# A change to a kernel

A Trainium2 kernel in raw Bass. Each change is traced through the code before it is run; then its result is given, and at the end why.

## The inputs

The reference program's inputs, by name, type and shape:

~~~text
x: float32 [128, 64, 1024]
itok_B_0_7: int32 [128]
itok_B_2182_4065: int32 [128]
itok_B_78_3631: int32 [128]
_lenS: int32 [128]
L0_cond_W_sess: float32 [8, 64, 128]
L0_cond_b_sess: float32 [8, 128]
L0_cond_W2: float32 [128, 64]
L0_cond_b2: float32 [64]
L1_cond_log_dt: float32 [64]
L1_cond_C: float32 [64, 64, 2]
L1_cond_log_A_real: float32 [64, 64]
L1_cond_A_imag: float32 [64, 64]
L1_cond_D: float32 [64]
~~~

## The kernel

This version passes the check below. Parts that the changes do not touch are left out, as marked.

~~~python
import math
from contextlib import ExitStack
import concourse.bass as bass
from concourse import mybir
ALU = mybir.AluOpType
ACT = mybir.ActivationFunctionType
AX_X = mybir.AxisListType.X
F32 = mybir.dt.float32
F16 = mybir.dt.float16
I32 = mybir.dt.int32
P = 128
SCALE = 256.0
UNSCALE = 1.0 / (SCALE * SCALE)
MAGIC = 12582912.0
TWO_PI_PARTS = (6.28125, 0.0019353071795864769)
LN2_PARTS = (0.693359375, -2.12194440054691e-04)
PI_BELOW = 3.1415925
def build_cond_residual(
    nc: bass.Bass,
    x: bass.AP,
    session_ids: bass.AP,
    seq_lens: bass.AP,
# ... lines 23 to 34 left out
):
    B, H, T = x.shape
    S, _, HID = W_sess.shape
    N = A_imag.shape[1]
    assert B == P and HID == P and 2 * H == P and 2 * N == P
    HALF = T // 2
    PAIRS = B // 2
    NB = T // P
    CHUNK = 256
    CHUNKS = T // CHUNK
    PER = CHUNK // P
    TA = TB = 16
    BASES = (1, 4, 16, 64, 256)
    assert TA * TB == CHUNK and HALF == 512 and CHUNKS == 4 and PER == 2
    KROW = CHUNK + P
    S_SCALE = 16.0
    C_SCALE = SCALE * SCALE / S_SCALE
    x1_dram = nc.dram_tensor("x1_scratch", (H, B, T), F32).ap()
    k_dram = nc.dram_tensor("k_bounce", (H, CHUNK), F32).ap()
    k_scratch = nc.dram_tensor("k_halves", (2, H, KROW), F16)
    halves_dram = k_scratch.ap()
    NX = 8
    NW = 12
    XS = 12
    XO = XS - NX
    NS = 4
    NT = 4
    KG = 4
    HG = H // KG
    AHEAD = 3
    with ExitStack() as ctx:
        def sb(name, shape, dt):
            return ctx.enter_context(nc.sbuf_tensor(name, shape, dt))
        def sem(name):
            return ctx.enter_context(nc.semaphore(name))
        psum = ctx.enter_context(nc.psum_tensor("psum", [P, 8, HALF], F32))
# ... lines 71 to 105 left out
        tab_k = sb("tab_k", [P, 5, H], F32)
        pow_c = sb("pow_c", [P, 4, 4, H], F32)
        pow_s = sb("pow_s", [P, 4, 4, H], F32)
        pow_t = sb("pow_t", [P, 4, H], F32)
        near_c = sb("near_c", [P, H, TB + 1], F32)
        near_s = sb("near_s", [P, H, TB + 1], F32)
        far_c = sb("far_c", [P, H, TA], F32)
        far_s = sb("far_s", [P, H, TA], F32)
        outer = sb("outer", [P, H, TA], F32)
        far_u = sb("far_u", [P, H, 2, TA], F32)
        far_v = sb("far_v", [P, H, 2, TA], F32)
# ... lines 117 to 127 left out
        d_col = sb("d_col", [H, 1], F32)
        xt = sb("xt", [P, XS, T], F32)
        xs = sb("xs", [P, NS, 2, T], F16)
        hid = sb("hid", [P, 2, 2, T], F32)
        tmp = sb("tmp", [P, T], F32)
        toep = sb("toep", [P, NT, 2, CHUNK], F16)
        gen = sb("gen", [P, 2, 2, CHUNK], F32)
        gen_t = sb("gen_t", [P, 2, CHUNK], F32)
        out_tab = sb("out_tab", [P, 2, 2, CHUNK], F16)
        in_tab = sb("in_tab", [P, 2, 2, PER, P], F16)
        turn_tab = sb("turn_tab", [P, 2, 2, P], F16)
        state = sb("state", [P, CHUNKS - 1, 2, B], F16)
        u_hi = xs[:, 0, :, :].rearrange("p s (k b) -> p s k b", b=P)
        u_lo = xs[:, 1, :, :].rearrange("p s (k b) -> p s k b", b=P)
        s_ids = sem("s_ids")
        s_lens = sem("s_lens")
        s_par = sem("s_par")
        s_wraw = sem("s_wraw")
        s_small = sem("s_small")
        s_bs = sem("s_bs")
        s_iota = sem("s_iota")
        s_ones = sem("s_ones")
        s_idsf = sem("s_idsf")
        s_idsmm = sem("s_idsmm")
        s_whi = sem("s_whi")
        s_ident0 = sem("s_ident0")
        s_ident = sem("s_ident")
        s_chain = sem("s_chain")
        s_onehot = sem("s_onehot")
        s_biasmm = sem("s_biasmm")
        s_bias = sem("s_bias")
        s_zeros = sem("s_zeros")
        s_offset = sem("s_offset")
        s_scale = sem("s_scale")
        s_wsplit = sem("s_wsplit")
        s_par2 = sem("s_par2")
        s_parT = sem("s_parT")
        s_tables = sem("s_tables")
        s_abs2 = sem("s_abs2")
        s_re = sem("s_re")
        s_inv = sem("s_inv")
        s_pool = sem("s_pool")
        s_parC = sem("s_parC")
        s_trig = sem("s_trig")
        s_gmat = sem("s_gmat")
        s_kmm = sem("s_kmm")
        s_kraw = sem("s_kraw")
        s_kbounce = sem("s_kbounce")
        s_krow = sem("s_krow")
        s_ksplit = sem("s_ksplit")
        s_kstored = sem("s_kstored")
        x_loaded = [sem(f"x_loaded{n}") for n in range(XS)]
        w_loaded = [sem(f"w_loaded{n}") for n in range(NW)]
        x1_stored = [sem(f"x1_stored{n}") for n in range(XS)]
        hi_by_act = sem("hi_by_act")
        hi_by_dve = sem("hi_by_dve")
        x_split = sem("x_split")
        h_ready = sem("h_ready")
        gelu_done = sem("gelu_done")
        o_ready = sem("o_ready")
        x1_ready = sem("x1_ready")
        t_loaded = [sem(f"t_loaded{n}") for n in range(NT)]
        c_loaded = [sem(f"c_loaded{n}") for n in range(NX)]
        out_stored = [sem(f"out_stored{n}") for n in range(NX)]
        c_last = sem("c_last")
        turned = sem("turned")
        u_hi_done = sem("u_hi_done")
        u_split = sem("u_split")
        conv_done = sem("conv_done")
        y_scaled = sem("y_scaled")
        out_ready = sem("out_ready")
        mask_ready = sem("mask_ready")
        gen_parts = sem("gen_parts")
        gen_made = sem("gen_made")
        gen_turned = sem("gen_turned")
        in_hi_done = sem("in_hi_done")
        in_split = sem("in_split")
        out_hi_done = sem("out_hi_done")
        out_split = sem("out_split")
        turn_made = sem("turn_made")
        state_made = sem("state_made")
        state_hi_done = sem("state_hi_done")
        state_split = sem("state_split")
        act_passed = sem("act_passed")
        pool_passed = sem("pool_passed")
        dve_passed = sem("dve_passed")
        tmp_done = sem("tmp_done")
        def hid_banks(s, j):
            at = 2 * (s % 2) if j == 0 else 4
            return psum[:, at:at + 2, :]
        mlp_banks = psum[:, 6:8, :]
        def flat(banks):
            return banks.rearrange("p a n -> p (a n)")
        def turn_bank(q):
            return psum[:, q, :]
        def y_bank(h, half):
            return psum[:, 2 + 2 * (h % 2) + half, :]
        def state_bank(c):
            at = 0 if c < 2 else B
            return psum[:, 6 if c == 0 else 7, at:at + B]
        in_bank = psum[:, 6, 0:CHUNK]
        mask = iota_t[:]
        small_col = {}
        def sm(name):
            if name not in small_col:
                small_col[name] = len(small_col)
            return small[:, small_col[name], :]
        kpsum = psum[:, 6, 0:HG * TB].rearrange("p (h b) -> p h b", b=TB)
        TRIG_PAIR = 8
        K_PAIR = 40
        SPLIT_PAIR = 46
        TOEP_PAIR = 54
        SHARE_PAIR = 40
        CSTEPS = H // NX
        EARLY = 2
        def parts_of(h):
            return 5 if h == 0 else 6 if h < EARLY else 2 if h < PARTED else 1
        PARTED = 5
        def by_dve(p):
            return p >= SHARE_PAIR and p % 2 == 1
        def act_halves(p):
            return p + 1 if p < SHARE_PAIR else SHARE_PAIR + (p - SHARE_PAIR) // 2 + 1
        def dve_halves(p):
            return (p - SHARE_PAIR) // 2 + 1
        def stored(p):
            return x1_stored[p % XS], 32 * (p // XS + 1)
        def load_rows(queue, h, begin, end):
            queue.dma_start(xt[begin:end, XO + h, :], x1_dram[h, begin:end, :]).then_inc(c_loaded[h], 16)
        block = ctx.enter_context(nc.Block())
        @block.sync
        def _(sp):
            for n, src in enumerate((channel_counts, session_ids, seq_lens)):
                sp.dma_start(ids_i[:, n, :], src.rearrange("(a b) -> a b", a=1)).then_inc(s_ids, 16)
            def load_x(p):
                sp.dma_start(xt[:, p % XS, :], x[2 * p:2 * p + 2].rearrange("b c t -> (b c) t")).then_inc(x_loaded[p % XS], 16)
            def store_x1(p):
                for j in range(2):
                    sp.dma_start(x1_dram[:, 2 * p + j:2 * p + j + 1, :].rearrange("c b t -> (c b) t"),
                                 xt[j * H:(j + 1) * H, p % XS, :]).then_inc(x1_stored[p % XS], 16)
            w_flat = w_tab[:].rearrange("p s h d -> p (s h d)")
            def offsets(at, n):
                _, values = nc.values_load_multi_w_load_instructions(
                    w_offset[0:1, 1, at:at + n], engines=[mybir.EngineType.SP],
                    min_val=0, max_val=(S - 1) * 2 * HID,
                    skip_runtime_bounds_check_because="w_offset is clamped to the table where it is made")
                return values
            def load_w(p, at):
                sp.dma_start(w_second[H:P, p % NW, :, :].rearrange("p h d -> p (h d)"),
                             w_flat[:, bass.ds(at, 2 * HID)]).then_inc(w_loaded[p % NW], 16)
            def stage1():
                for p in range(PAIRS):
                    if p % NX == 1 and p + NW - 1 < PAIRS:
                        at = offsets(p + NW - 1, min(NX, PAIRS - (p + NW - 1)))
                    if p == TRIG_PAIR:
                        store_zeros()
                    if p == K_PAIR + 2:
                        store_turned()
                    if p == K_PAIR + 4:
                        load_turned()
                    sp.wait_ge(x1_ready, 2 * p + 2)
                    if PAIRS - 4 <= p < PAIRS - 2:
                        for h in range(EARLY):
                            copy_rows(h, p)
                    store_x1(p)
                    q = p + XS - 2
                    if p >= 2 and q < PAIRS:
                        sp.wait_ge(*stored(q - XS))
                        load_x(q)
                    if p >= 1 and p + NW - 1 < PAIRS:
                        load_w(p + NW - 1, at[(p - 1) % NX])
                    if p == SPLIT_PAIR:
                        store_kernel()
                    if TOEP_PAIR <= p < TOEP_PAIR + NT:
                        if p == TOEP_PAIR:
                            sp.wait_ge(s_kstored, 64)
                        load_toeplitz(p - TOEP_PAIR, p - TOEP_PAIR)
                    if p == PAIRS - 3:
                        for n in range(PAIRS - NX, PAIRS - 4):
                            sp.wait_ge(*stored(n))
                        for h in range(EARLY):
                            load_rows(sp, h, 2 * (PAIRS - NX), 2 * (PAIRS - 4))
                    if p == PAIRS - 1:
                        for h in range(EARLY + 1, PARTED):
                            load_rows(sp, h, 0, 2 * (PAIRS - NX))
            def store_turned():
                sp.wait_ge(s_kraw, 1)
                for g in range(KG):
                    sp.dma_start(k_dram[g * HG:(g + 1) * HG].rearrange("h (a b) -> a h b", b=TB),
                                 k_raw[g * 32:g * 32 + TA]).then_inc(s_kbounce, 16)
            def load_turned():
                sp.wait_ge(s_kbounce, 16 * KG)
                sp.dma_start(k_rows[:], k_dram).then_inc(s_krow, 16)
            def store_kernel():
                sp.wait_ge(s_ksplit, 1)
                for half, src in enumerate((k_hi, k_lo)):
                    sp.dma_start(halves_dram[half, :, 0:CHUNK], src[:]).then_inc(s_kstored, 16)
            def store_zeros():
                sp.wait_ge(s_zeros, 1)
                for half in range(2):
                    sp.dma_start(halves_dram[half, :, CHUNK:KROW], zeros16[:]).then_inc(s_kstored, 16)
            def load_toeplitz(h, slot):
                row = halves_dram[:, bass.ds(h, 1), :]
                sp.dma_start(toep[:, slot % NT, :, :], bass.AP(k_scratch, row.offset, [[1, P], [H * KROW, 2], [1, CHUNK]])
                             ).then_inc(t_loaded[slot % NT], 16)
            def copy_rows(h, p):
                sp.dma_start(xt[2 * p:2 * p + 2, XO + h, :], xt[h:H + h + 1:H, p % XS, :]).then_inc(c_loaded[h], 16)
            load_x(0)
            for ap, src in ((par[:, 0:N], log_A_real), (par[:, N:2 * N], A_imag),
                            (par[:, 2 * N:4 * N], C.rearrange("h n z -> h (n z)")), (ex[:, 0, :], log_dt.partition_broadcast(P))):
                sp.dma_start(ap, src).then_inc(s_par, 16)
            load_x(1)
            sp.wait_ge(s_offset, 1)
            at = offsets(0, NX)
            load_x(2)
            sp.dma_start(w2_sb[:], W2).then_inc(s_small, 16)
            sp.wait_ge(s_wsplit, 1)
            load_w(0, at[0])
            for j in range(2):
                sp.dma_start(b2_col[j * H:(j + 1) * H, :], b2.rearrange("(s a) -> s a", a=1)).then_inc(s_small, 16)
            load_w(1, at[1])
            sp.dma_start(d_col[:], D.rearrange("(s a) -> s a", a=1)).then_inc(s_small, 16)
            load_w(2, at[2])
            for p in range(3, NX):
                load_x(p)
                load_w(p, at[p])
            sp.dma_start(len_i[:], conv_lens.rearrange("(b a) -> b a", a=1)).then_inc(s_lens, 16)
            at = offsets(NX, NW - NX)
            for p in range(NX, NW):
                load_x(p)
                load_w(p, at[p - NX])
            stage1()
            def load_channel(h, slot):
                sp.dma_start(xt[:, XO + slot, :], x1_dram[bass.ds(h, 1)].rearrange("a b t -> (a b) t")).then_inc(c_loaded[slot], 16)
            def store_out(h, slot):
                sp.dma_start(out[:, bass.ds(h, 1), :].rearrange("b a t -> (b a) t"), xt[:, XO + slot, :]).then_inc(out_stored[slot], 16)
            def stage2_step(i, first, last):
                for s in range(NX):
                    h = i * NX + s
                    if last and s == NX - 1:
                        for half in range(2):
                            sp.wait_ge(out_ready, 2 * h + 1 + half)
                            cols = slice(half * HALF, (half + 1) * HALF)
                            sp.dma_start(out[:, h, cols], xt[:, XO + s, cols]).then_inc(out_stored[s], 16)
                    else:
                        sp.wait_ge(out_ready, 2 * h + 2)
                        store_out(h, s)
                    if not (last and s > 0) and not (first and s == 0):
                        nxt = (s + NX - 1) % NX
                        sp.wait_ge(out_stored[nxt], 16 * (i + (1 if s > 0 else 0)))
                        load_channel(h + NX - 1, nxt)
                    if not (last and s + NT >= NX):
                        load_toeplitz(h + NT, s)
            for p in range(PAIRS - 4, PAIRS):
                sp.wait_ge(*stored(p))
            for h in range(EARLY, PARTED):
                load_rows(sp, h, 2 * (PAIRS - NX), 2 * PAIRS)
            for h in range(PARTED, NX):
                load_channel(h, h)
            stage2_step(0, True, False)
            with sp.Fori(1, CSTEPS - 1) as i:
                stage2_step(i, False, False)
            stage2_step(CSTEPS - 1, False, True)
            for s in range(NX):
                sp.wait_ge(out_stored[s], 16 * (CSTEPS + (1 if s == NX - 1 else 0)))
        @block.gpsimd
        def _(pool):
            nc.gpsimd.iota(iota_t[:], pattern=[[1, T]], base=0, channel_multiplier=0,
                           allow_small_or_imprecise_dtypes=True).then_inc(s_iota, 1)
            for n, base in enumerate(BASES):
                nc.gpsimd.memset(times[:, n:n + 1], float(base)).then_inc(s_iota, 1)
            nc.gpsimd.iota(part_index[:], pattern=[[0, 1]], base=0, channel_multiplier=1,
                           allow_small_or_imprecise_dtypes=True).then_inc(s_iota, 1)
            nc.gpsimd.memset(ident[:], 0.0).then_inc(s_ident0, 1)
            pool.wait_ge(s_ident0, 1)
            nc.gpsimd.affine_select(out=ident[:], in_=ident[:], compare_op=ALU.not_equal, fill=1.0, base=0,
                                    pattern=[[-1, P]], channel_multiplier=1).then_inc(s_ident, 1)
            done = [0]
            def link(ins):
                done[0] += 1
                ins.then_inc(s_pool, 1)
                pool.wait_ge(s_pool, done[0])
            mul = lambda o, a, b: nc.gpsimd.tensor_tensor(o, a, b, ALU.mult)
            add = lambda o, a, b: nc.gpsimd.tensor_tensor(o, a, b, ALU.add)
            sub = lambda o, a, b: nc.gpsimd.tensor_tensor(o, a, b, ALU.subtract)
            line = lambda o, a, m, c: nc.gpsimd.tensor_scalar(o, a, m, c, ALU.mult, ALU.add)
            shifted = lambda o, a, c, m: nc.gpsimd.tensor_scalar(o, a, c, m, ALU.add, ALU.mult)
            scaled = lambda o, a, m: nc.gpsimd.tensor_scalar(o, a, m, 1.0, ALU.mult, ALU.mult)
            pool.wait_ge(s_parC, 1)
            pool.wait_ge(s_par, 64)
            link(scaled(ex[:, 1, :], parT[:, 0, :], 1.0))
            v = ex[:]
            k = expo[:, 0:2, :]
            acc = expo[:, 2:4, :]
            link(line(k, v, 1.0 / math.log(2.0), MAGIC))
            link(shifted(k, k, -MAGIC, 1.0))
            for part in LN2_PARTS:
                link(scaled(acc, k, -part))
                link(add(v, v, acc))
            link(line(acc, v, 1.0 / math.factorial(7), 1.0 / math.factorial(6)))
            for n in range(5, -1, -1):
                link(mul(acc, acc, v))
                link(shifted(acc, acc, 1.0 / math.factorial(n), 1.0))
            link(shifted(v.bitcast(I32), k, 127.0, float(1 << 23)))
            link(mul(ex[:], acc, v))
            dt, rate = ex[:, 0, :], ex[:, 1, :]
            a_im, c_re, c_im = parT[:, 1, :], parT[:, 2, :], parT[:, 3, :]
            mul(sm("im"), a_im, dt)
            scaled(sm("a_re"), rate, -1.0)
            mul(sm("aim2"), a_im, a_im)
            link(mul(sm("abs2"), rate, rate))
            add(sm("abs2"), sm("abs2"), sm("aim2")).then_inc(s_abs2, 1)
            mul(sm("re"), sm("a_re"), dt).then_inc(s_re, 1)
            pool.wait_ge(s_re, 1)
            def over_times(v):
                return (v.unsqueeze(1).to_broadcast([P, 5, H]), times[:].unsqueeze(2).to_broadcast([P, 5, H]))
            mul(tab_re[:], *over_times(sm("re")))
            link(mul(tab_im[:], *over_times(sm("im"))))
            link(line(tab_k[:], tab_im[:], 1.0 / (2.0 * math.pi), MAGIC))
            link(nc.gpsimd.tensor_scalar(tab_k[:], tab_k[:], -MAGIC, -TWO_PI_PARTS[0], ALU.add, ALU.mult))
            link(add(tab_im[:], tab_im[:], tab_k[:]))
            link(scaled(tab_k[:], tab_k[:], TWO_PI_PARTS[1] / TWO_PI_PARTS[0]))
            link(add(tab_im[:], tab_im[:], tab_k[:]))
            nc.gpsimd.tensor_scalar(tab_im[:], tab_im[:], PI_BELOW, -PI_BELOW, ALU.min, ALU.max).then_inc(s_tables, 1)
            scaled(ident2[:], ident[:, 0:N], 1.0)
            nc.gpsimd.memset(pow_c[:, :, 3, :], 1.0)
            link(nc.gpsimd.memset(pow_s[:, :, 3, :], 0.0))
            link(add(ident2[:], ident2[:], ident[:, N:P]))
            pool.wait_ge(s_trig, 4)
            scaled(sm("sin"), tab_im[:, 0, :], 1.0)
            link(mul(tab_c[:], tab_c[:], tab_c[:]))
            link(scaled(sm("sin2"), tab_c[:, 0, :], 1.0))
            mul(tab_im[:], tab_im[:], tab_re[:])
            link(line(tab_c[:], tab_c[:], -2.0, 1.0))
            link(mul(tab_c[:], tab_c[:], tab_re[:]))
            one_c, one_s = tab_c[:, 0:4, :], tab_im[:, 0:4, :]
            scaled(pow_c[:, :, 2, :], one_c, 1.0)
            link(scaled(pow_s[:, :, 2, :], one_s, 1.0))
            for k in (1, 0):
                less_c, less_s = pow_c[:, :, k + 1, :], pow_s[:, :, k + 1, :]
                mul(pow_c[:, :, k, :], less_c, one_c)
                mul(pow_t[:], less_s, one_s)
                link(mul(pow_s[:, :, k, :], less_s, one_c))
                link(sub(pow_c[:, :, k, :], pow_c[:, :, k, :], pow_t[:]))
                link(mul(pow_t[:], less_c, one_s))
                link(add(pow_s[:, :, k, :], pow_s[:, :, k, :], pow_t[:]))
            def spread(dst_c, dst_s, base):
                shape = [P, H // 4, 4, 4]
                quarters = [slice(q * (H // 4), (q + 1) * (H // 4)) for q in range(4)]
                by_low = lambda t, hs: t[:, base, :, hs].rearrange("p k h -> p h k").unsqueeze(2).to_broadcast(shape)
                by_high = lambda t, hs: t[:, base + 1, :, hs].rearrange("p k h -> p h k").unsqueeze(3).to_broadcast(shape)
                split = lambda t, hs: t[:, hs].rearrange("p h (x y) -> p h x y", y=4)
                for a, b, dst, join in ((pow_c, pow_s, dst_c, sub), (pow_s, pow_c, dst_s, add)):
                    for hs in quarters:
                        mul(split(dst, hs), by_low(a, hs), by_high(pow_c, hs))
                        ins = mul(split(outer, hs), by_low(b, hs), by_high(pow_s, hs))
                    link(ins)
                    for hs in quarters:
                        ins = join(dst[:, hs], dst[:, hs], outer[:, hs])
                    link(ins)
            def in_quarters(op, *operands):
                for q in range(4):
                    ins = op(*(v[:, q * (H // 4):(q + 1) * (H // 4)] for v in operands))
                return ins
            def by_halves(dst, top, bottom, sign):
                link(in_quarters(lambda o, a: scaled(o, a, 1.0), dst[0:N], top[0:N]))
                link(in_quarters(lambda o, a: scaled(o, a, sign), dst[N:P], bottom[N:P]))
            spread(near_c[:, :, 1:], near_s[:, :, 1:], 0)
            scaled(near_c[:, :, 0], tab_c[:, 2, :], 1.0)
            link(scaled(near_s[:, :, 0], tab_im[:, 2, :], 1.0))
            by_halves(emat[:], near_c[:, :, 1:], near_s[:, :, 1:], 1.0)
            spread(far_c[:], far_s[:], 2)
            pool.wait_ge(s_inv, 1)
            link(mul(sm("em1"), sm("inv_t"), sm("t_step")))
            line(sm("cos"), sm("sin2"), -2.0, 1.0)
            link(line(sm("exp"), sm("em1"), 2.0, 1.0))
            mul(sm("er"), sm("em1"), sm("cos"))
            link(mul(sm("ei"), sm("exp"), sm("sin")))
            sub(sm("er"), sm("er"), sm("sin2"))
            link(scaled(sm("ei"), sm("ei"), 0.5))
            scaled(sm("inv"), sm("inv"), 4.0)
            mul(sm("zr"), sm("er"), sm("a_re"))
            mul(sm("zr2"), sm("ei"), a_im)
            mul(sm("zi"), sm("ei"), sm("a_re"))
            link(mul(sm("zi2"), sm("er"), a_im))
            add(sm("zr"), sm("zr"), sm("zr2"))
            link(sub(sm("zi"), sm("zi"), sm("zi2")))
            mul(sm("zr"), sm("zr"), sm("inv"))
            link(mul(sm("zi"), sm("zi"), sm("inv")))
            mul(sm("er"), c_re, sm("zr"))
            mul(sm("zr2"), c_im, sm("zi"))
            mul(sm("ei"), c_re, sm("zi"))
            link(mul(sm("zi2"), c_im, sm("zr")))
            sub(sm("er"), sm("er"), sm("zr2"))
            link(add(sm("ei"), sm("ei"), sm("zi2")))
            negated = lambda o, a, m: nc.gpsimd.tensor_scalar(o, a, m, -1.0, ALU.mult, ALU.mult)
            scaled(sm("p_top"), sm("er"), is_top[:, 0:1])
            negated(sm("q_top"), sm("ei"), is_top[:, 0:1])
            negated(sm("gp"), sm("ei"), is_bottom[:, 0:1])
            link(negated(sm("gq"), sm("er"), is_bottom[:, 0:1]))
            add(sm("gp"), sm("gp"), sm("p_top"))
            link(add(sm("gq"), sm("gq"), sm("q_top")))
            per_mode = lambda t: sm(t).unsqueeze(2).to_broadcast([P, H, TA])
            for dst, first, second, join in ((far_u[:, :, 0, :], "gp", "gq", add), (far_v[:, :, 0, :], "gq", "gp", sub)):
                in_quarters(mul, dst, far_c[:], per_mode(first))
                link(in_quarters(mul, outer[:], far_s[:], per_mode(second)))
                ins = in_quarters(join, dst, dst, outer[:])
                if join is add:
                    ins.then_inc(s_gmat, 1)
                    pool.wait_ge(s_gmat, 1)
                else:
                    link(ins)
            by_halves(far_u[:, :, 1, :], far_c[:], far_s[:], 1.0)
            link(in_quarters(lambda o, a: scaled(o, a, -1.0), far_v[0:N, :, 1, :], far_s[0:N]))
            link(in_quarters(lambda o, a: scaled(o, a, 1.0), far_v[N:P, :, 1, :], far_c[N:P]))
            whole_c, whole_s = tab_c[:, 4, :], tab_im[:, 4, :]
            scaled(turn_c[:, 0, :], whole_c, is_top[:, 0:1])
            scaled(turn_t[:, 0, :], whole_s, is_bottom[:, 0:1])
            scaled(turn_c[:, 1, :], whole_s, is_top[:, 0:1])
            link(scaled(turn_t[:, 1, :], whole_c, is_bottom[:, 0:1]))
            sub(turn_c[:, 0, :], turn_c[:, 0, :], turn_t[:, 0, :])
            link(add(turn_c[:, 1, :], turn_c[:, 1, :], turn_t[:, 1, :]))
            link(scaled(turn_c[:], turn_c[:], C_SCALE))
            link(scaled(turn_hl[:, :, 0, :].rearrange("p h k -> p k h"), turn_c[:], 1.0))
            link(scaled(turn_t[:], turn_hl[:, :, 0, :].rearrange("p h k -> p k h"), 1.0))
            link(sub(turn_hl[:, :, 1, :].rearrange("p h k -> p k h"), turn_c[:], turn_t[:]))
            pool.wait_ge(s_small, 64)
            pool.wait_ge(s_krow, 16)
            last = k_rows[:, CHUNK - 1:CHUNK]
            link(line(d_col[:], d_col[:], 1.0, 1.0))
            link(add(last, last, d_col[:]))
            link(scaled(k_rows[:], k_rows[:], SCALE))
            link(scaled(k_hi[:], k_rows[:], 1.0))
            sub(k_lo[:], k_rows[:], k_hi[:]).then_inc(s_ksplit, 1)
            def make_tables(i, s, first):
                h = i * NX + s
                at = s % 2
                shape = [P, 2, TA, TB]
                def near(t):
                    row = t[:, bass.ds(h, 1), 0:TB]
                    return bass.AP(row.tensor, row.offset, [row.ap[0], [1, 2], [0, TA], [1, TB]])
                far = lambda t: t[:, bass.ds(h, 1), :, :].rearrange("p a w x -> p (a w) x").unsqueeze(3).to_broadcast(shape)
                square = lambda t: t.rearrange("p w (x y) -> p w x y", y=TB)
                if not (first and s < 2):
                    pool.wait_ge(gen_turned, h - 1)
                    pool.wait_ge(out_split, h - 1)
                if not (first and s == 0):
                    pool.wait_ge(gen_made, h)
                parts = [slice(w, w + 1) for w in range(2)] if first and s < 2 else [slice(0, 2)]
                for w in parts:
                    mul(square(gen[:, at])[:, w], far(far_u)[:, w], near(near_c)[:, w])
                    ins = mul(square(gen_t[:])[:, w], far(far_v)[:, w], near(near_s)[:, w])
                ins.then_inc(gen_parts, 1)
                pool.wait_ge(gen_parts, h + 1)
                for w in parts:
                    ins = add(gen[:, at, w], gen[:, at, w], gen_t[:, w])
                ins.then_inc(gen_made, 1)
                if not (first and s < 2):
                    pool.wait_ge(conv_done, 2 * h - 2)
                pool.sem_inc(pool_passed, 1)
                mul(turn_tab[:, at].rearrange("p f (k n) -> p (f k) n", n=N),
                    turn_hl[:, bass.ds(h, 1)].rearrange("p a f k -> p (a f k)").unsqueeze(2).to_broadcast([P, 4, N]),
                    ident2[:].unsqueeze(1).to_broadcast([P, 4, N])).then_inc(turn_made, 1)
                pool.wait_ge(gen_made, h + 1)
                pool.sem_inc(pool_passed, 1)
                scaled(out_tab[:, at, 0, :], gen[:, at, 0, :], C_SCALE).then_inc(out_hi_done, 1)
            for s in range(NX):
                make_tables(0, s, True)
            with pool.Fori(1, CSTEPS) as i:
                for s in range(NX):
                    make_tables(i, s, False)
        @block.scalar
        def _(act):
            act.dma_start(ws_raw[:], W_sess.rearrange("s c d -> c s d")).then_inc(s_wraw, 16)
            act.dma_start(bs_sb[:], b_sess).then_inc(s_bs, 16)
            def split_hi(p):
                act.wait_ge(x_loaded[p % XS], 16 * (p // XS + 1))
                if p >= NS:
                    act.wait_ge(h_ready, p - NS + 1)
                act.sem_inc(act_passed, 1)
                nc.scalar.activation(xs[:, p % NS, 0, :], xt[:, p % XS, :], ACT.Copy,
                                     scale=channel_scale[:, p:p + 1]).then_inc(hi_by_act, 1)
            def evacuate_kernel():
                act.wait_ge(s_kmm, 1)
                nc.scalar.activation(k_raw[:], kpsum, ACT.Copy).then_inc(s_kraw, 1)
            def stage1(begin, end):
                for p in range(begin, end):
# ... lines 614 to 625 left out
                    if p == PAIRS - 4:
                        for n in range(PAIRS - XS, PAIRS - NX):
                            act.wait_ge(*stored(n))
                    if PAIRS - 4 <= p < PAIRS - 4 + EARLY + 1:
                        load_rows(act, p - (PAIRS - 4), 0, 2 * (PAIRS - NX))
            def copy_last_rows():
                for p in (PAIRS - 2, PAIRS - 1):
                    act.wait_ge(x1_ready, 2 * p + 2)
                    for h in range(EARLY):
                        done = c_last if h == 0 and p == PAIRS - 1 else c_loaded[h]
                        act.dma_start(xt[2 * p:2 * p + 2, XO + h, :], xt[h:H + h + 1:H, p % XS, :]).then_inc(done, 16)
            act.wait_ge(s_zeros, 1)
            nc.scalar.activation(warm[:], zeros16[:, 0:1], ACT.Gelu)
# ... lines 639 to 654 left out
            def split_u(i, s, q):
                h = i * NX + s
                act.wait_ge(turned, 2 * h + q + 1)
                act.sem_inc(act_passed, 1)
                nc.scalar.activation(u_hi[:, s % 2, q * (NB // 2):(q + 1) * (NB // 2), :].rearrange("p k b -> p (k b)"),
                                     turn_bank(q), ACT.Copy, scale=SCALE).then_inc(u_hi_done, 1)
            def split_in(i, s):
                h = i * NX + s
                act.wait_ge(gen_turned, h + 1)
                nc.scalar.activation(in_tab[:, s % 2, 0].rearrange("p k m -> p (k m)"), in_bank, ACT.Copy,
                                     scale=SCALE).then_inc(in_hi_done, 1)
            def split_state(h, c):
                act.wait_ge(state_made, 3 * h + c + 1)
                nc.scalar.activation(state[:, c, 0, :], state_bank(c), ACT.Copy,
                                     scale=S_SCALE * UNSCALE).then_inc(state_hi_done, 1)
            def unscale(h, s, half):
                act.wait_ge(conv_done, 2 * h + 2 - half)
                nc.scalar.activation(y_bank(s, half), y_bank(s, half), ACT.Copy, scale=UNSCALE).then_inc(y_scaled, 1)
# ... lines 673 to 701 left out
        def _(dve):
            chain = [0]
            def link(ins):
                chain[0] += 1
                ins.then_inc(s_chain, 1)
                dve.wait_ge(s_chain, chain[0])
            V = nc.vector
# ... lines 709 to 723 left out
            cnt_all, sid_all, seq_all = (psum[:, 3, n * B:(n + 1) * B] for n in range(3))
            of_pair = lambda t, j: t[j * H:(j + 1) * H, :].rearrange("p (n j) -> p n j", j=2)[:, :, j]
            for j in range(2):
                q = slice(j * H, (j + 1) * H)
                ins = V.tensor_scalar(channel_scale[q, :], of_pair(cnt_all, j), chan_of_part[q, 0:1], SCALE,
                                      ALU.is_gt, ALU.mult)
# ... lines 730 to 733 left out
            def spread_parameters():
                dve.wait_ge(s_par, 64)
                c_parts = par[:, 2 * N:4 * N].rearrange("h (n z) -> h n z", z=2)
                for k, v in enumerate((par[:, 0:N], par[:, N:2 * N], c_parts[:, :, 0], c_parts[:, :, 1])):
                    ins = V.tensor_copy(par2[:, k], v.unsqueeze(1).to_broadcast([H, 2, N]))
                ins.then_inc(s_par2, 1)
            def take_parameters():
                dve.wait_ge(s_parT, 1)
                V.tensor_copy(parT[:], psum[:, 6, 0:4 * H].rearrange("p (k h) -> p k h", k=4)).then_inc(s_parC, 1)
            def find_shortest():
                link(V.tensor_reduce(seq_min[:, 0:1], ids_f[:, 2, :], AX_X, ALU.min))
                link(V.tensor_copy(seq_min_i[:], seq_min[:, 0:1]))
            def reciprocals():
                dve.wait_ge(s_abs2, 1)
                dve.wait_ge(s_trig, 1)
                link(V.tensor_scalar(sm("one_minus_t"), sm("t_step"), -1.0, 1.0, ALU.mult, ALU.add))
                V.reciprocal(sm("inv"), sm("abs2"))
                V.reciprocal(sm("inv_t"), sm("one_minus_t")).then_inc(s_inv, 1)
            def split_hi(p):
                dve.wait_ge(h_ready, p - NS + 1)
                dve.wait_ge(x_loaded[p % XS], 16 * (p // XS + 1))
                dve.sem_inc(dve_passed, 1)
                V.tensor_scalar(xs[:, p % NS, 0, :], xt[:, p % XS, :], channel_scale[:, p:p + 1], None,
                                ALU.mult).then_inc(hi_by_dve, 1)
            def split_lo(p):
                if by_dve(p):
                    dve.wait_ge(hi_by_dve, dve_halves(p))
                else:
                    dve.wait_ge(hi_by_act, act_halves(p))
                V.scalar_tensor_tensor(out=xs[:, p % NS, 1, :], in0=xt[:, p % XS, :],
                                       scalar=channel_scale[:, p:p + 1], in1=xs[:, p % NS, 0, :],
                                       op0=ALU.mult, op1=ALU.subtract).then_inc(x_split, 1)
            def add_mlp(p, masked):
                s = p % XS
                if not masked:
                    for half in range(2):
                        cols = slice(half * HALF, (half + 1) * HALF)
                        dve.wait_ge(o_ready, 2 * p + half + 1)
                        V.scalar_tensor_tensor(out=xt[:, s, cols], in0=mlp_banks[:, half, :], scalar=b2_col[:, 0:1],
                                               in1=xt[:, s, cols], op0=ALU.add, op1=ALU.add).then_inc(x1_ready, 1)
                    return
                dve.wait_ge(o_ready, 2 * p + 2)
                if p > 0:
# ... lines 777 to 784 left out
            def stage1(masked):
                for p in range(PAIRS):
                    if p == TRIG_PAIR:
                        reciprocals()
                    if p + AHEAD < PAIRS:
                        if by_dve(p + AHEAD):
                            split_hi(p + AHEAD)
                        split_lo(p + AHEAD)
                    add_mlp(p, masked)
            def split_u(i, s, q):
                h = i * NX + s
                blocks = slice(q * (NB // 2), (q + 1) * (NB // 2))
                dve.wait_ge(u_hi_done, 2 * h + q + 1)
                V.scalar_tensor_tensor(out=u_lo[:, s % 2, blocks, :].rearrange("p k b -> p (k b)"),
                                       in0=turn_bank(q), scalar=SCALE,
                                       in1=u_hi[:, s % 2, blocks, :].rearrange("p k b -> p (k b)"),
                                       op0=ALU.mult, op1=ALU.subtract).then_inc(u_split, 1)
            def split_in(i, s):
                h = i * NX + s
                dve.wait_ge(in_hi_done, h + 1)
                V.scalar_tensor_tensor(out=in_tab[:, s % 2, 1].rearrange("p k m -> p (k m)"), in0=in_bank, scalar=SCALE,
                                       in1=in_tab[:, s % 2, 0].rearrange("p k m -> p (k m)"),
                                       op0=ALU.mult, op1=ALU.subtract).then_inc(in_split, 1)
            def split_out(i, s):
                h = i * NX + s
                dve.wait_ge(out_hi_done, h + 1)
                dve.sem_inc(dve_passed, 1)
                V.scalar_tensor_tensor(out=out_tab[:, s % 2, 1, :], in0=gen[:, s % 2, 0, :], scalar=C_SCALE,
                                       in1=out_tab[:, s % 2, 0, :], op0=ALU.mult, op1=ALU.subtract).then_inc(out_split, 1)
            def split_state(h, c):
                dve.wait_ge(state_hi_done, 3 * h + c + 1)
                V.scalar_tensor_tensor(out=state[:, c, 1, :], in0=state_bank(c), scalar=S_SCALE * UNSCALE,
                                       in1=state[:, c, 0, :], op0=ALU.mult, op1=ALU.subtract).then_inc(state_split, 1)
            def finish(h, s, half):
                dve.wait_ge(y_scaled, 2 * h + 2 - half)
                dve.sem_inc(dve_passed, 1)
                y = y_bank(s, half)
                backwards = bass.AP(y.tensor, y.offset + HALF - 1, [y.ap[0], [-1, HALF]])
                cols = slice((1 - half) * HALF, (2 - half) * HALF)
                V.copy_predicated(xt[:, XO + s % NX, cols], mask[:, cols].bitcast(I32), backwards).then_inc(out_ready, 1)
            def step2(i, first, last):
# ... lines 826 to 884 left out
        def _(pe):
            M = nc.tensor.matmul
            def keep_busy(n):
                for _ in range(n):
                    M(psum[:, 0, 0:P], zeros16[:], zeros16[:], start=True, stop=True)
# ... lines 890 to 898 left out
            def turn_parameters():
                pe.wait_ge(s_par2, 1)
                pe.wait_ge(s_ident, 1)
                for k in range(4):
                    ins = nc.tensor.transpose(psum[:, 6, k * H:(k + 1) * H], par2[:, k].rearrange("h a n -> h (a n)"),
                                              ident[0:H, 0:H])
                ins.then_inc(s_parT, 1)
            w_flat = w_tab[:].rearrange("p s h d -> p (s h d)")
            def offsets(i):
                _, values = nc.values_load_multi_w_load_instructions(
                    w_offset[0:1, 0, bass.ds(i * NX, NX)], engines=[mybir.EngineType.PE],
                    min_val=0, max_val=(S - 1) * 2 * HID,
                    skip_runtime_bounds_check_because="w_offset is clamped to the table where it is made")
                return values
            def hidden(p, at):
                pe.wait_ge(w_loaded[p % NW], 16 * (p // NW + 1))
# ... lines 915 to 917 left out
                for bank in range(2):
                    cols = slice(bank * HALF, (bank + 1) * HALF)
                    for n, (weight, half) in enumerate(((0, 0), (0, 1), (1, 0))):
                        M(hid_banks(p, 0)[:, bank, :], w_flat[:, bass.ds(at + weight * HID, HID)],
# ... lines 922 to 925 left out
            def output(p):
                pe.wait_ge(gelu_done, 2 * p + 2)
                for bank in range(2):
                    if p > 0:
                        pe.wait_ge(x1_ready, 2 * p - 1 + bank)
                    for j in range(2):
                        ins = M(mlp_banks[j * H:(j + 1) * H, bank, :], w2_sb[:],
                                hid[:, p % 2, j, bank * HALF:(bank + 1) * HALF], start=True, stop=True)
                    ins.then_inc(o_ready, 1)
            def kernel_products():
                pe.wait_ge(s_gmat, 1)
                pe.wait_ge(x1_ready, 2 * K_PAIR - 2)
                for n in range(HG):
                    for g in range(KG):
                        h = g * HG + n
                        ins = M(kpsum[g * 32:g * 32 + TA, n, :], far_u[:, h, 0, :], emat[:, h, :], start=True, stop=True)
                ins.then_inc(s_kmm, 1)
# ... lines 943 to 961 left out
            def turn(i, s, q, first):
                h = i * NX + s
                if q == 0:
                    pe.wait_ge(c_loaded[s], 16 * (i + parts_of(s)))
                if not (first and s == 0):
                    pe.wait_ge(u_split, 2 * h - 1 + q)
                for b in range(NB // 2):
                    k = q * (NB // 2) + b
                    ins = nc.tensor.transpose(turn_bank(q)[:, b * P:(b + 1) * P], xt[:, XO + s, k * P:(k + 1) * P], ident[:])
                ins.then_inc(turned, 1)
            def turn_first(q):
                rows = 2 * (PAIRS - 1)
                if q == 0:
                    pe.wait_ge(c_loaded[0], 16 * parts_of(0))
                for b in range(NB // 2):
                    k = q * (NB // 2) + b
                    block = slice(k * P, (k + 1) * P)
                    nc.tensor.transpose(turn_bank(q)[:, b * P:b * P + rows], xt[0:rows, XO, block], ident[0:rows, 0:rows])
                    ins = M(turn_bank(q)[:, b * P + rows:(b + 1) * P], xt[:, (PAIRS - 1) % XS, block], ident[:, 0:H + 1:H],
                            start=True, stop=True)
                ins.then_inc(turned, 1)
            def turn_gen(i, s):
                h = i * NX + s
                pe.wait_ge(gen_made, h + 1)
                for b in range(PER):
                    ins = nc.tensor.transpose(in_bank[:, b * P:(b + 1) * P], gen[:, s % 2, 1, b * P:(b + 1) * P], ident[:])
                ins.then_inc(gen_turned, 1)
            TERMS = ((0, 0), (0, 1), (1, 0))
            u_halves = (u_hi, u_lo)
            def take_in(i, s, c):
# ... lines 992 to 995 left out
                elif c == 1:
                    pe.wait_ge(turn_made, h + 1)
                else:
                    pe.wait_ge(u_split, 2 * h + 2)
                    pe.wait_ge(state_split, 3 * h + 2)
# ... lines 1001 to 1010 left out
            def chunk_of_y(s, c):
                at = CHUNK * (1 - c % 2)
                return y_bank(s, 1 - c // 2)[:, at:at + CHUNK]
            def own(i, s, c, first):
                h = i * NX + s
                if c == 0:
                    pe.wait_ge(t_loaded[s % NT], 16 * (i * (NX // NT) + s // NT + 1))
                    if not (first and s < 2):
                        pe.wait_ge(out_ready, 2 * h - 2)
                y = chunk_of_y(s, c)
                for b in range(PER):
                    for n, (half, u) in enumerate(TERMS):
                        M(y[:, 0:CHUNK - b * P], u_halves[u][:, s % 2, PER * c + b, :], toep[:, s % NT, half, b * P:CHUNK],
                          start=c % 2 == 0 and b == 0 and n == 0, stop=False)
            def carried(i, s, c):
                h = i * NX + s
                if c == 1:
                    pe.wait_ge(out_split, h + 1)
                pe.wait_ge(state_split, 3 * h + c)
                for n, (half, u) in enumerate(TERMS):
                    ins = M(chunk_of_y(s, c), state[:, c - 1, u, :], out_tab[:, s % 2, half, :],
                            start=False, stop=c % 2 == 1 and n == 2)
                if c % 2 == 1:
                    ins.then_inc(conv_done, 1)
# ... lines 1035 to 1061 left out
_INS = ['x', 'itok_B_0_7', 'itok_B_2182_4065', 'itok_B_78_3631', '_lenS', 'L0_cond_W_sess', 'L0_cond_b_sess',
        'L0_cond_W2', 'L0_cond_b2', 'L1_cond_log_dt', 'L1_cond_C', 'L1_cond_log_A_real', 'L1_cond_A_imag', 'L1_cond_D']
_OUTS = [((128, 64, 1024), 'float32')]
def kernel(**inputs):
# ... lines 1066 to 1071 left out
    for name in _INS:
        a = _np.ascontiguousarray(inputs[name])
        arrays[f"in_{name}_dram"] = a
        args.append(nc.dram_tensor(f"in_{name}_dram", a.shape, _mybir.dt.from_np(a.dtype), kind="ExternalInput").ap())
    for i, (shape, dtype) in enumerate(_OUTS):
        dt = _mybir.dt.from_np(_np.dtype(dtype))
        args.append(nc.dram_tensor(f"out_{i}_dram", shape, dt, kind="ExternalOutput").ap())
    build_cond_residual(nc, *args)
    r = _run(nc, [arrays], core_ids=[0])
    got = tuple(r.results[0][f"out_{i}_dram"] for i in range(len(_OUTS)))
    return got[0]
~~~

## The check

Each version is built for the chip and then run in the instruction-level simulator with its race detector on. The run must end, and the outputs must be finite and agree with the reference within bounds. A version can fail by a data race, a semaphore race, a deadlock, NaN or inf, wrong values, a read of memory that it has not written, or a refusal by the build. The simulator fills memory that was never written with NaN and refuses most reads of bytes that still belong to an earlier tile.

## Change 1, to the kernel above

~~~diff
--- before.py
+++ after.py
@@ -241,8 +241,8 @@
         CSTEPS = H // NX
         EARLY = 2
         def parts_of(h):
-            return 5 if h == 0 else 6 if h < EARLY else 2 if h < PARTED else 1
-        PARTED = 5
+            return NX if h == 0 else NX + 1 if h < EARLY else 2 if h < PARTED else 1
+        PARTED = 4
         def by_dve(p):
             return p >= SHARE_PAIR and p % 2 == 1
         def act_halves(p):
@@ -285,10 +285,15 @@
                     if p == K_PAIR + 4:
                         load_turned()
                     sp.wait_ge(x1_ready, 2 * p + 2)
-                    if PAIRS - 4 <= p < PAIRS - 2:
+                    if PAIRS - NX + 2 <= p < PAIRS - 2:
                         for h in range(EARLY):
                             copy_rows(h, p)
                     store_x1(p)
+                    if p == PAIRS - NX + 1:
+                        for h in range(EARLY):
+                            sp.wait_ge(*stored(PAIRS - XS + h))
+                            for n in (p - 1, p):
+                                copy_rows(h, n)
                     q = p + XS - 2
                     if p >= 2 and q < PAIRS:
                         sp.wait_ge(*stored(q - XS))
@@ -297,15 +302,10 @@
                         load_w(p + NW - 1, at[(p - 1) % NX])
                     if p == SPLIT_PAIR:
                         store_kernel()
-                    if TOEP_PAIR <= p < TOEP_PAIR + NT:
+                    if TOEP_PAIR <= p < TOEP_PAIR + 2:
                         if p == TOEP_PAIR:
                             sp.wait_ge(s_kstored, 64)
                         load_toeplitz(p - TOEP_PAIR, p - TOEP_PAIR)
-                    if p == PAIRS - 3:
-                        for n in range(PAIRS - NX, PAIRS - 4):
-                            sp.wait_ge(*stored(n))
-                        for h in range(EARLY):
-                            load_rows(sp, h, 2 * (PAIRS - NX), 2 * (PAIRS - 4))
                     if p == PAIRS - 1:
                         for h in range(EARLY + 1, PARTED):
                             load_rows(sp, h, 0, 2 * (PAIRS - NX))
@@ -381,8 +381,12 @@
                 sp.wait_ge(*stored(p))
             for h in range(EARLY, PARTED):
                 load_rows(sp, h, 2 * (PAIRS - NX), 2 * PAIRS)
+            for n in range(EARLY):
+                sp.wait_ge(c_loaded[n], 16 * parts_of(n))
             for h in range(PARTED, NX):
                 load_channel(h, h)
+                if h - PARTED < NT - 2:
+                    load_toeplitz(h - PARTED + 2, h - PARTED + 2)
             stage2_step(0, True, False)
             with sp.Fori(1, CSTEPS - 1) as i:
                 stage2_step(i, False, False)
@@ -471,18 +475,22 @@
                 link(mul(pow_t[:], less_c, one_s))
                 link(add(pow_s[:, :, k, :], pow_s[:, :, k, :], pow_t[:]))
             def spread(dst_c, dst_s, base):
-                shape = [P, H // 4, 4, 4]
-                quarters = [slice(q * (H // 4), (q + 1) * (H // 4)) for q in range(4)]
-                by_low = lambda t, hs: t[:, base, :, hs].rearrange("p k h -> p h k").unsqueeze(2).to_broadcast(shape)
-                by_high = lambda t, hs: t[:, base + 1, :, hs].rearrange("p k h -> p h k").unsqueeze(3).to_broadcast(shape)
-                split = lambda t, hs: t[:, hs].rearrange("p h (x y) -> p h x y", y=4)
+                shape = [P, H // 2, 3, 3]
+                halves = [slice(q * (H // 2), (q + 1) * (H // 2)) for q in range(2)]
+                by_low = lambda t, hs: t[:, base, 0:3, hs].rearrange("p k h -> p h k").unsqueeze(2).to_broadcast(shape)
+                by_high = lambda t, hs: t[:, base + 1, 0:3, hs].rearrange("p k h -> p h k").unsqueeze(3).to_broadcast(shape)
+                square = lambda t, hs: t[:, hs].rearrange("p h (x y) -> p h x y", y=4)
+                inner = lambda t, hs: square(t, hs)[:, :, 0:3, 0:3]
+                every = slice(0, H)
                 for a, b, dst, join in ((pow_c, pow_s, dst_c, sub), (pow_s, pow_c, dst_s, add)):
-                    for hs in quarters:
-                        mul(split(dst, hs), by_low(a, hs), by_high(pow_c, hs))
-                        ins = mul(split(outer, hs), by_low(b, hs), by_high(pow_s, hs))
+                    for hs in halves:
+                        mul(inner(dst, hs), by_low(a, hs), by_high(pow_c, hs))
+                        ins = mul(inner(outer, hs), by_low(b, hs), by_high(pow_s, hs))
                     link(ins)
-                    for hs in quarters:
-                        ins = join(dst[:, hs], dst[:, hs], outer[:, hs])
+                    scaled(square(dst, every)[:, :, 3, :], a[:, base].rearrange("p k h -> p h k"), 1.0)
+                    scaled(square(dst, every)[:, :, 0:3, 3], a[:, base + 1, 0:3].rearrange("p k h -> p h k"), 1.0)
+                    for hs in halves:
+                        ins = join(inner(dst, hs), inner(dst, hs), inner(outer, hs))
                     link(ins)
             def in_quarters(op, *operands):
                 for q in range(4):
~~~

### Trace

1. The hunks, in order.
 - `parts_of`: 8 for h=0, 9 for h=1; `PARTED` 5 to 4. This touches the waits on `c_loaded`.
 - `stage1` on SP: the `copy_rows` window becomes 58..61. A new block at p=57 waits for stored(52) and stored(53), then copies the rows of pairs 56 and 57 into xt slots 4 and 5.
 - `load_toeplitz` in stage 1 covers h=0,1 only. The block at p=61 (waits for stored(56..59), `load_rows` of rows 112..119) is removed.
 - After stage 1: waits on `c_loaded[0]` and `c_loaded[1]`; toeplitz 2 and 3 loaded between channel loads.
 - `spread` on Pool: 3x3 inner products, plus two `scaled` copies for the border, on pow_c/pow_s, near/far and outer.

2. Counts on `c_loaded`. For h=0: Activation's `load_rows(act, 0, 0, 112)` gives 1, the p=57 block gives 2, p=58..61 give 4, and `copy_last_rows` gives 1 (p=62; p=63 goes to `c_last`). The sum is 8 = NX. For h=1: 1+2+4+2 = 9 = NX+1. For h=2: Activation's part plus the tail gives 2. For h=3: SP's part at p=63 plus the tail gives 2. For h=4..7: one `load_channel`. PE waits for `16 * (i + parts_of(s))`, and the next load on a slot comes only after `out_ready` and `out_stored`. The counts agree, and no other increment can meet these waits.

3. Do the early copies overwrite live data? Channel 0 goes to slot XO+0 = 4, last used by pair 52 (52 % 12 = 4); channel 1 goes to slot 5, pair 53. `sp.wait_ge(*stored(PAIRS - XS + h))` waits x1_stored[4] and [5] for 160, the final value of both. Vector finished with those pairs before their x1_ready. The destination rows 112..115 are disjoint from Activation's 0..111. The sources, slots 8 and 9, are complete at x1_ready 116. For p=58..61 the sources are slots 10, 11, 0, 1, and the two stored waits have already passed. This place is sound.

4. Can `load_channel(4)` overwrite slot 8 while the copy of pair 56 reads it? The new loop waits for `c_loaded[0]` = 128 and `c_loaded[1]` = 144, which cover every copy out of slots 8..11. The copy counted on `c_last` reads slot 3, which no channel load writes. The copies are covered, and all those increments come from DMAs that need nothing from SP's later code, so no cycle shows. Where `copy_last_rows` is called is left out.

5. The p=63 load for h=3 reads rows 0..111 into slot 7 (pair 55). SP itself has no wait for stored(55). Activation waits for stored(52..55) at its p=60 (`range(PAIRS - XS, PAIRS - NX)`), and later Activation work leads through gelu_done, o_ready and x1_ready to SP's wait at p=63. The printed chain needs a later GELU, which `output(63)` requires. The order holds transitively.

6. The removed block took `for n in range(PAIRS - NX, PAIRS - 4): sp.wait_ge(*stored(n))` with it, which is stored(56), (57), (58), (59): x1_stored[8], [9], [10], [11], each at 32*5 = 160. Which waits on those remain?
 - `sp.wait_ge(*stored(q - XS))` is stored(p-2) with q = p+10 < 64, so p ≤ 53 and the last is stored(51).
 - The p=57 block covers 52 and 53.
 - Activation's loop covers 52..55.
 - The loop after stage 1 is `range(PAIRS - 4, PAIRS)`: 60..63, meaning x1_stored[0..3] at 192. These are other semaphores.
 None covers 56..59. Act lines 614-625 and later parts are left out; nothing printed there supplies the wait.

7. What depends on those stores? `load_rows(sp, h, 112, 128)` for h=2,3 reads x1_dram[h, 112:128]. Rows 112..119 are written by `store_x1(56)`..`store_x1(59)`, so this is a read after write in DRAM. Also `load_channel(4)`..(7) read all 128 rows of x1_dram and write slots 8..11, which are exactly the sources of `store_x1(56..59)`: a write after read in SBUF. The new `c_loaded` waits prove that the copies have ended, which are different DMAs from the stores.

8. Could the queue supply the order? All of these are issued by SP. The Trainium skill's DMA page says that completion is not FIFO per issuing engine and that a dependent DMA needs a wait on the first one's completion semaphore. It also describes the semaphore write as strongly ordered after earlier writes on the same SDMA engine, so stored(60) at its full count may cover the older writes physically where all 16 engines take part. That is no wait on the stores' own semaphores, and the base kernel waits on every pair of 60..63 separately, as a detector that takes only semaphore order would require. The suspicion stands: an unordered pair.

9. Toeplitz. Slots 2 and 3 of toep are written for the first time at the new place, after `s_kstored` 64 was waited for at p=54 on the same queue. t_loaded[2] and [3] still get one increment before step 0. PE waits for 16 on each; the next loads (h=6, 7) come in `stage2_step` after out_ready of channels 2 and 3. No harm there.

10. `spread`. Index 3 of pow holds (1, 0), and dst[x][y] = low[y] with high[x]. For x=3 the cosine is low_c*1 - low_s*0 = pow_c[base], and the sine is pow_s[base]: `a[:, base]` in both passes. For y=3 the value is a[:, base+1, 0:3]. Shapes: [P, 64, 4] against [P, 64, 4], and [P, 64, 3] against [P, 64, 3]. Sixteen cells are filled: 9 + 4 + 3. `outer` is read only in its inner 3x3, which was written and linked. The border writes are disjoint from the joins, and their sources were linked earlier. Each pass still ends in `link(ins)`. Operands are fp32 in SBUF with at most three free dims, as the broadcasts already had. Values are unchanged.

11. Weighing. Counts, slot reuse for the copies, toeplitz loads and the spread algebra hold. The lost waits for stored(56..59) leave the tail `load_rows` for channels 2 and 3 unordered against four stores to x1_dram, met first, and then `load_channel(4..7)` against the same stores' reads of slots 8..11. A race detector is expected to report this whatever the timing. The remaining doubt is whether later completions on SP's queue are credited to older DMAs, or whether an unseen line waits. The forecast is a data race.

Verdict before the run: it fails with a data race (chance of passing: 27 in 100).

### Result

The version passed the check. It also gave the right result on a Trainium2 chip.

## Why change 1 passed

A near version failed with a data race:

~~~text
RaceCondition: Single-core race (core 0)
WRITE(xt) without proper synchronization with prior op READ(xt) that updates x1_stored4 to 160, but this WRITE only waited on x1_stored4 >= 128. Both are SDMA packets (numbered per (queue, engine) ring, over the whole run, in the order their producers registered them): prior is packets on HWDGE queue of SP (qSPDynamicHW) engines 0,1,2,3,4,5,6,7,8,9,10,11,12,13,14,15 (#251 on engine 0); current is packets on HWDGE queue of SP (qSPDynamicHW) engines 0,1 (#263 on engine 0): the two DMAs spray these bytes over their engines differently (or the simulator does not know which engine moves which byte  [cut]
[cut]
~~~

From that version to this one:

~~~diff
--- before.py
+++ after.py
@@ -286,8 +286,13 @@
                         load_turned()
                     sp.wait_ge(x1_ready, 2 * p + 2)
-                    if PAIRS - NX <= p < PAIRS - 2:
+                    if PAIRS - NX + 2 <= p < PAIRS - 2:
                         for h in range(EARLY):
                             copy_rows(h, p)
                     store_x1(p)
+                    if p == PAIRS - NX + 1:
+                        for h in range(EARLY):
+                            sp.wait_ge(*stored(PAIRS - XS + h))
+                            for n in (p - 1, p):
+                                copy_rows(h, n)
                     q = p + XS - 2
                     if p >= 2 and q < PAIRS:
~~~

The easiest break is the early write into live xt slots. `copy_rows(h, p)` writes xt slots 4 and 5, whose rows `store_x1(52)` and `store_x1(53)` read. The near version began these copies at p=56 with no wait on those stores. Its message names `x1_stored4`: updated to 160 by the earlier read, yet waited on only to 128. 160 is 32*(52//12+1), pair 52; 128 is pair 40, likely the wait taken before `load_x(52)`. This version puts `sp.wait_ge(*stored(PAIRS - XS + h))` in front of the first copies.

The removed waits for stored(56..59) are the second place. The tail loop waits for stored(60..63). Each later store moves 64 rows, so by the DMA page's rule it uses 16 engines, and so do stores 56..59. That page says a semaphore increment is a strongly ordered write that lands after every earlier write of its SDMA engine, so the full counts cover the older stores, and their source reads too. The message fits: it complains where the write ran on engines 0,1 and the read on all 16. That the detector credits this order is likely, inferred from the pass. The new `c_loaded` waits cover the two-engine copies out of slots 8..11, which the 128-row loads of `load_channel` would overwrite.

The trace in hindsight. The wrong finding came in step 8, and step 11 and the verdict rest on it; step 6's list of waits and step 7's list of dependent accesses are right. Step 8 noted that "stored(60) at its full count may cover the older writes physically where all 16 engines take part", then set it aside for "a detector that takes only semaphore order would require", an assumption never tested. The base kernel's waits on 60..63 do not prove it, since pair 63 is newest and the others may be spare. The printed shapes decide the matter: `xt[j * H:(j + 1) * H, p % XS, :]` is 64 partitions to 64 DRAM rows, so k is 16 for every store, and stores 60..63 are issued later by the same queue. The quoted non-FIFO warning concerns a later DMA on fewer engines, which is not this case. Step 7's two hazards are therefore ordered, both in DRAM and in slots 8..11. Step 3 rightly closed the danger that the near version shows, and step 4 the copies' reads. Steps 2, 9 and 10 recount correctly.

To carry over. When a change drops a DMA completion wait, check whether a later waited DMA on the same queue uses every engine of the older one (k from both outer dims). If so, the strongly ordered increment covers it; where a two-partition copy overwrites a 64-partition store's source, look for the store's own wait or a wait on such a later DMA.
